# A change to a kernel

A Trainium2 kernel in raw Bass. Each change is traced through the code before it is run; then its result is given, and at the end why.

## The inputs

From the reference program:

~~~python
kernel_name = 'mk_conv_attn_hybrid_d2_conv_nchw384_987a26'
~~~

The reference program's inputs, by name, type and shape:

~~~text
x: float32 [4, 384, 32, 32]
L0_conv_w_qkv: float32 [384, 1152]
L0_conv_w_proj: float32 [384, 384]
L0_conv_b_proj: float32 [384]
L0_conv_table_q: float32 [8, 225, 48]
L0_conv_table_k: float32 [8, 225, 48]
L0_conv_table_v: float32 [8, 225, 48]
L1_attn_mem: float32 [64, 384]
L1_attn_qkv_w: float32 [384, 1152]
L1_attn_qkv_b: float32 [1152]
L1_attn_proj_w: float32 [384, 384]
L1_attn_proj_b: float32 [384]
L1_ffn_gate_w: float32 [384, 4]
L1_ffn_gate_b: float32 [4]
L1_ffn_w1: float32 [4, 384, 1536]
L1_ffn_b1: float32 [4, 1536]
L1_ffn_w2: float32 [4, 1536, 384]
L1_ffn_b2: float32 [4, 384]
~~~

## The kernel

This version passes the check below. Parts that the changes do not touch are left out, as marked.

~~~python
from contextlib import ExitStack
import concourse.bass as bass
from concourse import mybir
F32 = mybir.dt.float32
F32R = mybir.dt.float32r
ACT = mybir.ActivationFunctionType
ALU = mybir.AluOpType
AX_X = mybir.AxisListType.X
P = 128
B, C, HH, WW = 4, 384, 32, 32
N = HH * WW
T = B * N
# ... lines 13 to 15 left out
SPAN = 15
MAXD = 7
EXT = 2 * WW - 1
# ... lines 19 to 22 left out
CH_ROWS = [4, 4, 4, 3]
NCH = len(CH_ROWS)
GROUP = 12
ROWF = WW
# ... lines 27 to 32 left out
class Scope:
# ... lines 34 to 39 left out
    def sb(self, name, shape, dt=F32):
        return self.ctx.enter_context(self.nc.sbuf_tensor(name, shape, dt))
    def ps(self, name, shape, dt=F32):
        return self.ctx.enter_context(self.nc.psum_tensor(name, shape, dt))
    def sem(self, name):
        s = self.ctx.enter_context(self.nc.semaphore(name))
        self.sems.append(s)
        return s
# ... lines 48 to 51 left out
def norm_qkv(nc, x, w_qkv, tv, mhalf, qs, ks, vs, tve):
    with Scope(nc) as s:
# ... lines 54 to 64 left out
        pg = s.ps("pg", [P, 2, 512])
        pq = s.ps("pq", [P, 4, 512])
# ... lines 67 to 70 left out
        sums = s.sem("sums")
# ... lines 72 to 83 left out
        with nc.Block() as block:
            @block.sync
            def _(sp):
# ... lines 87 to 89 left out
                lo = WW - 1 - MAXD
                for h in range(HEADS):
                    sp.dma_start(tve[h, :, lo:lo + SPAN, :], tv[h]).then_inc(ext_out, 16)
                    sp.dma_start(tve[h, :, 0:lo, :], tv[h, :, 0:1, :].broadcast_to([SPAN, lo, HD])).then_inc(ext_out, 16)
                    sp.dma_start(tve[h, :, lo + SPAN:EXT, :],
                                 tv[h, :, SPAN - 1:SPAN, :].broadcast_to([SPAN, EXT - lo - SPAN, HD])).then_inc(ext_out, 16)
                for i, (part, m) in enumerate(PIECES):
# ... lines 97 to 109 left out
            def _(pool):
                pool.memset(grp[:], 1.0 / GROUP).then_inc(grp_step, 1)
                g3 = grp[:].rearrange("p (g r) -> p g r", r=4)
                pool.wait_ge(grp_step, 1)
                pool.affine_select(out=g3, in_=g3, compare_op=ALU.is_ge, fill=0.0, base=0,
                                   pattern=[[-4, 32], [0, 4]], channel_multiplier=1).then_inc(grp_step, 1)
                pool.wait_ge(grp_step, 2)
                pool.affine_select(out=g3, in_=g3, compare_op=ALU.is_ge, fill=0.0, base=3,
                                   pattern=[[4, 32], [0, 4]], channel_multiplier=-1).then_inc(grp_step, 1)
                pool.wait_ge(stat_step, 3 * CT * B + 5)
                pool.tensor_tensor(rstd[:], rstd[:], mhalf[:, 0:B], ALU.pow).then_inc(powed, 1)
            @block.vector
            def _(dve):
# ... lines 123 to 138 left out
                dve.tensor_tensor(dev[:], mv[:, :, :, 0], mean[:].rearrange("p (o b) -> p o b", o=1).broadcast_to([P, CT, B]),
# ... lines 140 to 145 left out
                dve.tensor_tensor(var[:], mv[:, :, :, 1], dev[:], ALU.add).then_inc(stat_step, 1)
                n += 1
                dve.wait_ge(sums, 2)
                dve.tensor_scalar(rstd[:], pg[:, 1, 0:B], 1e-5, None, ALU.add).then_inc(stat_step, 1)
# ... lines 150 to 154 left out
                for i, (part, m) in enumerate(PIECES):
# ... lines 156 to 168 left out
            def _(act):
                for i, (part, m) in enumerate(PIECES):
                    for nb in range(0, NB, 2):
                        j = i * NB + nb
                        act.wait_ge(prod, j + 1)
                        if i >= 2:
                            act.wait_ge(stored[i % 2], 16 * (i // 2))
                        act.activation(st[:, i % 2, nb * 512:(nb + 1) * 512], pq[0:PIECE, j % 4, :], ACT.Copy,
                                       scale=SCALE if part == 0 else 1.0).then_inc(copied_act, 1)
                for i in range(0, NV, 2):
                    act.wait_ge(prod, NQK + i + 1)
                    if i >= 16:
                        act.wait_ge(vstored[i // 8 % 2], 16 * (i // 16))
                    act.activation(vst[:, i // 8 % 2, i % 8, :], pq[:, (NQK + i) % 4, 0:C], ACT.Copy).then_inc(copied_act, 1)
            @block.tensor
            def _(pe):
# ... lines 185 to 194 left out
                def free(j):
                    if j >= 4:
                        pe.wait_ge(copied_dve if j % 2 else copied_act, (j - 4) // 2 + 1)
                for i, (part, m) in enumerate(PIECES):
                    for nb in range(NB):
                        j = i * NB + nb
                        pe.wait_ge(normed, min(CT * (nb // 2 + 1), CT * B))
                        free(j)
# ... lines 203 to 207 left out
                for i in range(NV):
                    free(NQK + i)
# ... lines 210 to 214 left out
def bias_tables(nc, tkq, qs, ks, us, ws):
    PER = 4
    with Scope(nc) as s:
        qk = s.sb("qk", [KP, 2, 2, B, HH, WW])
        tab = s.sb("tab", [HD, 2, 2, SPAN, SPAN])
        ext = s.sb("ext", [HD, 2, 2, SPAN, EXT])
        win = s.sb("win", [KP, 2, WW, P])
        st = [s.sb(f"bst{i}", [P, B * HH, WW]) for i in range(4)]
        win_dve = s.sem("win_dve")
        win_act = s.sem("win_act")
        pb = s.ps("pb", [P, 4, 4, P])
# ... lines 226 to 232 left out
        with nc.Block() as block:
            @block.vector
            def _(dve):
                dve.memset(qk[:].rearrange("p s a b y x -> p (s a b y x)"), 0.0)
                dve.memset(win[:].rearrange("p a x e -> p (a x e)"), 0.0)
        lo = WW - 1 - MAXD
        HU = 2 * NCH
        UNITS = [(which, c) for _ in range(PER) for c in range(NCH) for which in range(2)]
        def stores(which, c):
            return CH_ROWS[c] if which else 1
        def stored_before(u):
            return sum(stores(*UNITS[v]) for v in range(u % 4, u, 4))
        def window_of(u):
            which, c = UNITS[u]
            rows = CH_ROWS[c]
            src = ext[:, u // HU % 2, which, c * 4:c * 4 + rows, 0:WW]
            src = bass.AP(tensor=src.tensor, offset=src.offset, ap=[list(src.ap[0]), [1, WW], [EXT, rows], [1, WW]])
            return win[0:HD, u % 2, :, 0:rows * WW].rearrange("d x (r e) -> d x r e", r=rows), src
        def windows(eng, u, part):
# ... lines 252 to 258 left out
            else:
                eng.activation(dst[:, DVE_COLS:WW], src[:, DVE_COLS:WW], ACT.Copy).then_inc(win_act, 1)
        DVE_COLS = 20
        def evac(eng, odd):
            for u, (which, c) in enumerate(UNITS):
# ... lines 264 to 269 left out
                n = CH_ROWS[c] * 32
# ... lines 271 to 280 left out
        def extend(dve, i):
            k = i % 2
            dve.wait_ge(tab_in[k], 16 * (i // 2 + 1))
            for a, fac in ((0, 1.0), (1, SCALE)):
                dve.tensor_scalar(ext[0:HD, k, a, :, lo:lo + SPAN], tab[:, k, a], fac, None, ALU.mult).then_inc(extended, 1)
                dve.tensor_scalar(ext[0:HD, k, a, :, 0:lo], tab[:, k, a, :, 0:1].broadcast_to([HD, SPAN, lo]),
                                  fac, None, ALU.mult).then_inc(extended, 1)
                dve.tensor_scalar(ext[0:HD, k, a, :, lo + SPAN:EXT],
                                  tab[:, k, a, :, SPAN - 1:SPAN].broadcast_to([HD, SPAN, EXT - lo - SPAN]),
                                  fac, None, ALU.mult).then_inc(extended, 1)
        with nc.Fori(0, HEADS // PER) as turn:
            with nc.Block() as block:
                @block.sync
                def _(sp):
# ... lines 295 to 304 left out
                    for u, (which, c) in enumerate(UNITS):
# ... lines 306 to 308 left out
                        rows = CH_ROWS[c]
                        sp.wait_ge(copied_act, 4 * (u + 1))
                        sp.wait_ge(copied_dve, 4 * (u + 1))
                        if which == 0:
                            sp.dma_start(us[bass.ds(h, 1), :, 0:rows * 32, c, :].rearrange("h g p f -> p (h g) f"),
                                         st[u % 4][0:rows * 32].rearrange("p (g f) x -> p g (f x)", g=8)).then_inc(out[u % 4], 16)
                        else:
                            for r in range(rows):
# ... lines 317 to 321 left out
                def _(dve):
                    extend(dve, 0)
                    evac(dve, 1)
                @block.scalar
                def _(act):
                    evac(act, 0)
                @block.tensor
                def _(pe):
                    for u, (which, c) in enumerate(UNITS):
                        n = CH_ROWS[c] * 32
                        if u % HU == 0:
                            pe.wait_ge(qk_in[u // HU % 2], 32 * (u // HU // 2 + 1))
                        pe.wait_ge(win_dve, u + 1)
                        pe.wait_ge(win_act, u + 1)
                        for q in range(8):
                            j = u * 8 + q
                            if j >= 4:
                                pe.wait_ge(copied_dve if j % 2 else copied_act, (j - 4) // 2 + 1)
                            for i in range(4):
                                x = q * 4 + i
                                mov = qk[:, u // HU % 2, which, :, :, x]
                                if which == 0:
                                    mov = mov.rearrange("d b y -> d y b")
                                mm = pe.matmul(pb[0:n, j % 4, i, :], win[:, u % 2, WW - 1 - x, 0:n], mov, start=True, stop=True)
                            mm.then_inc(prod, 1)
            s.clear()
def attention(nc, ident, qs, ks, vs, us, ws, tve, os_):
    GR = 4
    NG = HH // GR
    HALF = HH // 2
    PADR = MAXD
    PRB = 3
    with Scope(nc) as s:
        kk = s.sb("kk", [KP, B, N])
        qg = s.sb("qg", [KP, 2, B, GR * WW])
        ug = s.sb("ug", [P, 2, NCH, GR * P])
        wt = s.sb("wt", [P, SPAN * HH, WW])
        vh = s.sb("vh", [P, T // P, HD])
        tvx = s.sb("tvx", [P, NCH, WW, HD])
        pr = s.sb("pr", [P, PRB * (HH + PADR) + PADR, WW])
        edge_lo = s.sb("edge_lo", [P, 2, 4, WW])
        edge_hi = s.sb("edge_hi", [P, 2, 3, WW])
# ... lines 364 to 371 stand in the diff
        ps = s.ps("ps_s", [P, 2, 2, 512])
        ptp = s.ps("ptp", [P, 2, 4, P])
        rtp = s.ps("rtp", [P, 4, P])
        po = s.ps("po", [P, 512])
        zeroed = s.sem("zeroed")
        v_in, tv_in = s.sem("v_in"), s.sem("tv_in")
        EARLY = [((1, SPAN), (0, 8), 14), ((1, SPAN), (8, 16), 22), ((SPAN - 1, SPAN), (16, HH), 25)]
        LATE = [((0, 1), (0, HH), MAXD), ((1, SPAN - 1), (16, 24), 10), ((1, SPAN - 1), (24, HH), 18)]
        late_in = [s.sem(f"late_in{i}") for i in range(len(LATE))]
        next_in = s.sem("next_in")
# ... lines 382 to 387 stand in the diff
        normed = s.sem("normed2")
        turned = s.sem("turned")
        turned_rel = s.sem("turned_rel")
        pt_copied = s.sem("pt_copied")
        rt_copied = s.sem("rt_copied")
        vprod = s.sem("vprod")
        o_step = s.sem("o_step")
        o_out = s.sem("o_out")
        def rows_of(y, a, b):
# ... lines 397 to 410 stand in the diff
            dst = wt[:].rearrange("p (a y) x -> p a (y x)", a=SPAN)[:, a0:a1, y0 * WW:y1 * WW]
            sp.dma_start(dst, ws[bass.ds(h, 1)].rearrange("h b x a f -> (h b x) a f")[:, a0:a1, y0 * WW:y1 * WW]
                         ).then_inc(done, 16)
        def load_keys(sp, h, done):
            sp.dma_start(kk[0:HD].rearrange("d b n -> d (b n)"),
                         ks[bass.ds(h, 1)].rearrange("h d n -> (h d) n")).then_inc(done, 16)
        def load_group(sp, h, g, done):
            sp.dma_start(qg[0:HD, g % 2], qs[bass.ds(h, 1)].rearrange("h d (b n) -> (h d) b n", b=B)[
                :, :, g * GR * WW:(g + 1) * GR * WW]).then_inc(done, 16)
            sp.dma_start(ug[:, g % 2, 0:3], us[bass.ds(h, 1), g, :, 0:3, :].rearrange("h p c f -> (h p) c f")).then_inc(done, 16)
            sp.dma_start(ug[0:96, g % 2, 3], us[bass.ds(h, 1), g, 0:96, 3, :].rearrange("h p f -> (h p) f")).then_inc(done, 16)
        NEXT_DMAS = len(EARLY) + 4
        with nc.Block() as block:
            @block.sync
            def _(sp):
                for part in EARLY:
                    load_table(sp, 0, part, next_in)
                sp.wait_ge(zeroed, 2)
                load_keys(sp, 0, next_in)
                load_group(sp, 0, 0, next_in)
                sp.wait_ge(next_in, 16 * NEXT_DMAS)
            @block.vector
            def _(dve):
# ... lines 434 to 445 stand in the diff
                @block.sync
                def _(sp):
                    load_table(sp, h, LATE[0], late_in[0])
                    load_group(sp, h, 1, grp_in[1])
                    sp.dma_start(vh[:], vs[:, :, bass.ds(h * HD, HD)]).then_inc(v_in, 16)
                    load_table(sp, h, LATE[1], late_in[1])
                    load_table(sp, h, LATE[2], late_in[2])
                    for c in range(NCH):
                        for r in range(CH_ROWS[c]):
# ... lines 455 to 461 stand in the diff
                    def early(i):
                        if not last:
                            sp.wait_ge(biased, EARLY[i][2] + 1)
                            load_table(sp, h + 1, EARLY[i], next_in)
                    for g in range(2, NG):
                        if g == 5:
                            early(0)
                        if g == HALF // GR + 2:
                            store(0)
                        if g == NG - 1:
                            early(1)
                        sp.wait_ge(scored, GR * (g - 1))
                        load_group(sp, h, g, grp_in[g % 2])
                    early(2)
                    if not last:
                        sp.wait_ge(scored, GR * (NG - 1))
                        load_group(sp, h + 1, 0, next_in)
                        sp.wait_ge(scored, HH)
# ... lines 480 to 485 left out
                def _(pe):
                    def scores(y):
                        g = y // GR
                        if y % GR == 0 and g >= 1:
                            pe.wait_ge(grp_in[g % 2], 48 * ((g + 1) // 2))
                        if y >= 2:
                            pe.wait_ge(biased, y - 1)
                        for half in range(2):
                            for b in range(B):
# ... lines 495 to 516 stand in the diff
                        pe.wait_ge(normed, y + 1)
                        for i in range(2):
                            if y >= 1:
                                pe.wait_ge(pt_copied, 2 * y - 1 + i)
                            for k in range(4):
                                r0 = PADR + (i * 4 + k) * 4
                                mm = pe.matmul(ptp[:, i, k, :], rows_of(y, r0, r0 + 4), ident[:], start=True,
                                               stop=True, is_transpose=True)
                            mm.then_inc(turned, 1)
                        if y >= 1:
                            pe.wait_ge(rt_copied, y)
                        for c, rows in enumerate((edge_lo[:, y % 2], rows_of(y, y + 4, y + 8),
                                                  rows_of(y, y + 8, y + 12), edge_hi[:, y % 2])):
                            n = CH_ROWS[c] * 32
                            mm = pe.matmul(rtp[0:n, c, :], rows, ident[:], start=True, stop=True, is_transpose=True)
                        mm.then_inc(turned_rel, 1)
# ... lines 533 to 539 stand in the diff
                        free(n)
                        for pair in range(B // 2):
                            for k in range(8):
                                for odd in range(2):
# ... lines 544 to 549 stand in the diff
                        if half == 0:
                            pe.wait_ge(tv_in, 16 * SPAN)
                        for q in range(2):
                            free(n + q)
                            for i in range(8):
                                for c in range(NCH):
                                    rows = CH_ROWS[c] * 32
                                    for odd in range(2):
                                        x = q * 16 + 2 * i + odd
                                        mov = rt[0:rows, c].rearrange("p y (b x) -> p y b x", b=B)[:, :, :, x]
                                        mm = pe.matmul(po[odd * 64:odd * 64 + HD, i * 64:(i + 1) * 64],
# ... lines 561 to 573 stand in the diff
                            n += 2
                        if t >= 0:
# ... lines 576 to 581 stand in the diff
                        dve.wait_ge(scored, y + 1)
                        if y >= PRB:
                            dve.wait_ge(turned_rel, y - PRB + 1)
# ... lines 585 to 595 stand in the diff
                            ins = dve.tensor_tensor_reduce(
                                rows_of(y, PADR + a, PADR + b),
                                ps[:, y % 2].rearrange("p a f -> p (a f)")[:, a * 32:b * 32].rearrange("p (y x) -> p y x", x=WW),
                                tabl, -1.0, nmax[:, y % 2, i - 1:i] if i else BIG, ALU.add, ALU.min,
                                nmax[:, y % 2, i:i + 1])
                            ins.then_inc(biased if i == NSP[y] - 1 else bias_step, 1)
                    def normalise(y):
                        dve.wait_ge(exped, y + 1)
                        dve.reciprocal(rinv[:, y % 2:y % 2 + 1], rsum[:, y % 2:y % 2 + 1]).then_inc(norm_step, 1)
                        dve.wait_ge(norm_step, 2 * y + 1)
                        dve.tensor_scalar(rows_of(y, PADR, PADR + HH), rows_of(y, PADR, PADR + HH),
                                          rinv[:, y % 2:y % 2 + 1], None, ALU.mult).then_inc(norm_step, 1)
                        dve.wait_ge(norm_step, 2 * y + 2)
                        if y >= 2:
                            dve.wait_ge(turned_rel, y - 1)
                        dve.tensor_reduce(edge_lo[:, y % 2, 0, :], rows_of(y, 0, y + 1).rearrange("p y x -> p x y"),
                                          AX_X, ALU.add)
                        dve.tensor_copy(edge_lo[:, y % 2, 1:4, :], rows_of(y, y + 1, y + 4))
                        dve.tensor_reduce(edge_hi[:, y % 2, 2, :],
# ... lines 615 to 621 stand in the diff
                        y0 = g * GR % HALF
# ... lines 623 to 628 stand in the diff
                            dve.wait_ge(vprod, n + q + 1)
                            dve.wait_ge(o_step, n + q)
                            for odd in range(2):
                                o = oh[:, :, :, q * 16 + odd:(q + 1) * 16:2].rearrange("d b y x -> d x y b")
# ... lines 633 to 643 stand in the diff
                            n += 2
                        if y < HH:
                            bias(y)
                        if 1 <= y <= HH:
                            normalise(y - 1)
                    out_values(NG - 1, n)
                    out_table(n + 1)
                @block.scalar
                def _(act):
                    for y in range(HH + 1):
                        if y < HH:
# ... lines 655 to 657 left out
                            act.activation(rows_of(y, PADR, PADR + HH), rows_of(y, PADR, PADR + HH), ACT.Exp,
# ... lines 659 to 663 left out
                        for i in range(2):
                            act.wait_ge(turned, 2 * t + i + 1)
                            act.activation(pt[:, i * 4:(i + 1) * 4, t % GR, :], ptp[:, i], ACT.Copy).then_inc(pt_copied, 1)
                        act.wait_ge(turned_rel, t + 1)
                        act.activation(rt[:, 0:3, t % HALF, :], rtp[:, 0:3], ACT.Copy)
                        act.activation(rt[0:96, 3, t % HALF, :], rtp[0:96, 3], ACT.Copy).then_inc(rt_copied, 1)
# ... lines 670 to 673 left out
def skewed(src):
    row = list(src.ap[-2])[0]
    return bass.AP(tensor=src.tensor, offset=src.offset, ap=[[row, WW], [row, WW], [1, HD]])
def layer_norm(dve, step, n, powed, m, x, bst, bmv, rstd, xn):
# ... lines 678 to 681 left out
    dve.tensor_scalar(rstd, bmv[:, 1:2], 1e-5, None, ALU.add).then_inc(step, 1)
    dve.wait_ge(powed, m + 1)
    dve.tensor_scalar(xn, x, bmv[:, 0:1], rstd, ALU.subtract, ALU.mult).then_inc(step, 1)
def window(nc, xt, w_proj0, b_proj0, mem_t, mem, qkv_w, qkv_b, qkb, proj_w, proj_b, ident, mhalf, os_, x2):
# ... lines 686 to 688 left out
    with Scope(nc) as s:
# ... lines 690 to 715 left out
        pm = s.ps("pm", [P, 2, 512])
        pqk = s.ps("pqk", [P, 2, 512])
        psc = s.ps("psc", [P, 2, 2, KEYS])
        ptr = s.ps("ptr", [P, 2, 4, P])
# ... lines 720 to 748 left out
        with nc.Block() as block:
            @block.vector
            def _(dve):
                dve.memset(wqk[:].rearrange("p t a h e -> p (t a h e)"), 0.0).then_inc(zer, 1)
                dve.memset(wp1[:].rearrange("p t c -> p (t c)"), 0.0).then_inc(zer, 1)
                dve.memset(vp[:].rearrange("p t c -> p (t c)"), 0.0).then_inc(zer, 1)
                dve.memset(kb[:, NT // 2:NT].rearrange("p t h k -> p (t h k)"), 0.0).then_inc(zer, 1)
                dve.wait_ge(wl, 16 * LOADS)
                dve.tensor_scalar(bqk[:, 0], bqk[:, 0], SCALE, None, ALU.mult)
            @block.gpsimd
            def _(pool):
                pool.memset(kb[:, 0:NT // 2].rearrange("p t h k -> p (t h k)"), 0.0).then_inc(kb_zer, 1)
                pool.memset(qt[:].rearrange("p h n -> p (h n)"), 0.0)
                pool.memset(yt[:].rearrange("p h n -> p (h n)"), 0.0)
                pool.memset(mask[:].rearrange("p a k -> p (a k)"), 0.0).then_inc(msk, 1)
                pool.wait_ge(msk, 1)
                pool.affine_select(out=mask[:, 0, MEM:MEM + WIN], in_=mask[:, 0, MEM:MEM + WIN], compare_op=ALU.is_ge,
                                   fill=MASKED, base=0, pattern=[[1, WIN]], channel_multiplier=-1)
                pool.memset(mask[:, 1, MEM:MEM + WIN], MASKED)
                for a in range(2):
                    m = mask[:, a, MEM + WIN:KEYS]
                    pool.affine_select(out=m, in_=m, compare_op=ALU.is_ge, fill=MASKED, base=0,
                                       pattern=[[-1, P]], channel_multiplier=1).then_inc(msk, 1)
                    pool.wait_ge(msk, 2 + 2 * a)
                    pool.affine_select(out=m, in_=m, compare_op=ALU.is_ge, fill=MASKED, base=WIN,
                                       pattern=[[1, P]], channel_multiplier=-1).then_inc(msk, 1)
            @block.sync
            def _(sp):
# ... lines 777 to 780 left out
                load(brow[:, 0], b_proj0.rearrange("(o n) -> o n", o=1).broadcast_to([P, C]))
                load(brow[:, 1], qkv_b[2 * C:3 * C].rearrange("(o n) -> o n", o=1).broadcast_to([P, C]))
                load(brow[:, 2], proj_b.rearrange("(o n) -> o n", o=1).broadcast_to([P, C]))
# ... lines 784 to 799 left out
        with nc.Block() as block:
            @block.scalar
            def _(act):
                for t in range(4):
                    act.activation(kb[0:HD, 2 * t + 1, :, 0:MEM], kb[0:HD, 2 * t, :, 0:MEM], ACT.Copy)
                for t, u in ((1, 0), (3, 2), (5, 4)):
                    act.activation(vp[0:MEM, t], vp[0:MEM, u], ACT.Copy)
            @block.vector
            def _(dve):
                for t, u in ((6, 4), (7, 4)):
                    dve.tensor_copy(vp[0:MEM, t], vp[0:MEM, u])
        def turn_xn(pe, t):
# ... lines 812 to 814 left out
            for c in range(CT):
                mm = pe.matmul(ptr[:, t % 2, c, :], xn[:, t % 2, c * P:(c + 1) * P], ident[:], start=True, stop=True,
                               is_transpose=True)
            mm.then_inc(xn_turned, 1)
        QK = [(half, a, hp) for half in range(2) for a in range(2) for hp in range(HEADS // 2)]
        EARLY = len(QK) // 2
        def project_qk(pe, j):
            half, a, hp = QK[j]
# ... lines 823 to 825 left out
            for c in range(CT):
                mm = pe.matmul(pqk[:, j % 2, :], wqk[:, c, a, 2 * hp:2 * hp + 2].rearrange("p h e -> p (h e)"),
                               xnt[:, c, half * 512:(half + 1) * 512], start=(c == 0), stop=(c == CT - 1))
# ... lines 829 to 847 left out
        def turn_probs(pe, u):
            pe.wait_ge(scaled, u + 1)
            for k in range(4):
                if k % 2 == 0 and u >= 1:
                    pe.wait_ge(p_copied, 2 * (u - 1) + k // 2 + 1)
                for c in range(2):
                    mm = pe.matmul(ptr[:, k // 2, k % 2 * 2 + c, :], pr[:, u % 3, k, c * P:(c + 1) * P], ident[:],
                                   start=True, stop=True, is_transpose=True)
# ... lines 856 to 878 left out
        with nc.Fori(0, B) as b:
            with nc.Block() as block:
                @block.sync
                def _(sp):
                    for t in range(NT):
                        if t >= 2:
                            sp.wait_ge(proj0, t - 1)
                            sp.wait_ge(f_step, 5 * (t - 2) + 1)
                        tok = bass.ds(b * N + t * P, P)
                        sp.dma_start(oin[:, t % 2], os_.rearrange("(c p) n -> p c n", p=P)[:, :, tok]).then_inc(tile_in[t % 2], 16)
                        sp.dma_start(xin[:, t % 2], xt[tok, :]).then_inc(tile_in[t % 2], 16)
                    for t in range(NT):
                        sp.wait_ge(x2_added, t + 1)
                        sp.dma_start(x2[bass.ds(b * N + t * P, P), :], x1[:, t]).then_inc(x2_out, 16)
                    sp.wait_ge(x2_out, 16 * NT)
                @block.gpsimd
                def _(pool):
                    def bias(t):
                        pool.wait_ge(tile_in[t % 2], 32 * (t // 2 + 1))
                        pool.tensor_tensor(xin[:, t % 2], xin[:, t % 2], brow[:, 0], ALU.add).then_inc(xb_added, 1)
                    bias(0)
                    for t in range(NT):
                        if t + 1 < NT:
                            bias(t + 1)
                        pool.wait_ge(f_step, 5 * t + 4)
                        pool.tensor_tensor(rstd[:], rstd[:], mhalf[:, 0:1], ALU.pow).then_inc(powed, 1)
                @block.tensor
                def _(pe):
# ... lines 907 to 938 left out
                def _(dve):
                    def add_v(t):
                        dve.wait_ge(v_done, t + 1)
                        if t + 1 < NT:
                            dve.tensor_tensor(vp[WIN:P, t + 1], pqk[WIN:P, t % 2, 0:C], brow[WIN:P, 1], ALU.add)
                        dve.tensor_tensor(vv[:, t], pqk[:, t % 2, 0:C], brow[:, 1], ALU.add).then_inc(v_added, 1)
                    n = 0
                    for t in range(NT):
                        dve.wait_ge(proj0, t + 1)
                        dve.wait_ge(xb_added, t + 1)
                        dve.tensor_tensor(x1[:, t], pm[:, t % 2, 0:C], xin[:, t % 2], ALU.add).then_inc(f_step, 1)
# ... lines 950 to 958 left out
                    def copy_qk(j):
                        half, a, hp = QK[j]
# ... lines 961 to 963 left out
                        if a == 0:
                            dve.tensor_scalar(qt[0:HD, h, half * 512:(half + 1) * 512], src, SCALE, bqk[:, 0, h:h + 1],
                                              ALU.mult, ALU.add).then_inc(qk_dve, 1)
                        else:
                            s4 = src.rearrange("d (t k) -> d t k", k=P)
                            m = 4 if half == 0 else 3
                            dve.tensor_scalar(kb[0:HD, half * 4 + 1:half * 4 + 1 + m, h, MEM:MEM + WIN], s4[:, 0:m, WIN:P],
                                              bqk[:, 1, h:h + 1], None, ALU.add)
                            dve.tensor_scalar(kb[0:HD, half * 4:half * 4 + 4, h, MEM + WIN:KEYS], s4,
                                              bqk[:, 1, h:h + 1], None, ALU.add).then_inc(qk_dve, 1)
                    for j in range(EARLY):
                        copy_qk(j)
                    def divide(u):
# ... lines 977 to 979 left out
                        dve.tensor_tensor(pr[:, u % 3], pr[:, u % 3],
                                          rinv[:, u % 2].rearrange("p (h o) -> p h o", o=1).broadcast_to([P, 4, KEYS]),
                                          ALU.mult).then_inc(scaled, 1)
                    def residual(t):
                        dve.wait_ge(proj1, t + 1)
                        dve.tensor_tensor(x1[:, t], pm[:, 1, 0:C], x1[:, t], ALU.add).then_inc(x2_half, 1)
                        dve.wait_ge(x2_half, t + 1)
                        dve.tensor_tensor(x1[:, t], x1[:, t], brow[:, 2], ALU.add).then_inc(x2_added, 1)
                    for u in range(U + 5):
                        if u < U:
                            t, q = divmod(u, 2)
                            for k in range(4):
# ... lines 992 to 994 left out
                                dve.tensor_tensor_reduce(pr[:, u % 3, k, :], psc[:, k // 2, k % 2, :], mask[:, 1 if t == 0 else 0],
                                                         -1.0, BIG, ALU.add, ALU.min, nmax[:, u % 2, k:k + 1]).then_inc(masked, 1)
# ... lines 997 to 1003 left out
                def _(act):
# ... lines 1005 to 1007 left out
                    def copy_qk(j):
                        half, a, hp = QK[j]
# ... lines 1010 to 1049 left out
def experts(nc, x2, gate_w, gate_b, w1, b1, w2, b2, ident, mhalf, xns, out):
# ... lines 1051 to 1058 left out
    with Scope(nc) as s:
# ... lines 1060 to 1109 left out
        with nc.Block() as block:
            @block.sync
            def _(sp):
                sp.dma_start(gw[:], gate_w.rearrange("(t p) n -> p t n", p=P)).then_inc(wl, 16)
                sp.dma_start(gb[:], gate_b.rearrange("(o n) -> o n", o=1).broadcast_to([P, EXPERTS])).then_inc(wl, 16)
                for i in range(NB):
                    sp.dma_start(acc[:, i * TT:(i + 1) * TT], x2[i * TB:(i + 1) * TB, :].rearrange("(t p) c -> p t c", p=P)
                                 ).then_inc(x_in[i], 16)
                for i in range(NB):
                    sp.wait_ge(copied, TT * (i + 1))
                    sp.dma_start(xns[i], xs[:, i % 2].rearrange("p t n -> p (t n)")).then_inc(xn_out[i % 2], 16)
                for i in range(2):
                    sp.wait_ge(xn_out[i], 16 * NB // 2)
            @block.gpsimd
            def _(pool):
                pool.memset(tri[:].rearrange("p j e -> p (j e)"), 1.0).then_inc(tri_step, 1)
                pool.wait_ge(tri_step, 1)
                pool.affine_select(out=tri[:], in_=tri[:], compare_op=ALU.is_gt, fill=0.0, base=0,
                                   pattern=[[-1, EXPERTS], [1, EXPERTS]], channel_multiplier=0).then_inc(tri_step, 1)
                for i in range(NB):
                    pool.wait_ge(ln, LN_STEPS * i + 2 * TT + 1)
                    pool.tensor_tensor(rstd[:], rstd[:], mhalf[:, 0:TT], ALU.pow).then_inc(powed, 1)
            @block.tensor
            def _(pe):
# ... lines 1134 to 1154 left out
            def _(act):
                for t in range(NTT):
                    i, k = divmod(t, TT)
                    src = pd[:, t % 2, 0:C].rearrange("p (c n) -> p c n", c=CT)
                    act.wait_ge(turned, t + 1)
                    if i >= 2 and k == 0:
                        act.wait_ge(xn_out[i % 2], 16 * (i // 2))
                        act.wait_ge(g_done, TT * (i - 1))
                    act.activation(xs[:, i % 2, :, k * P:(k + 1) * P], src, ACT.Copy).then_inc(copied, 1)
                act.wait_ge(g_step, 3)
                act.activation(g[:], g[:], ACT.Exp).then_inc(g_exp, 1)
            @block.vector
            def _(dve):
                for i in range(NB):
# ... lines 1169 to 1178 left out
                    dve.tensor_scalar(rstd[:], bmv[:, :, 1], 1e-5, None, ALU.add).then_inc(ln, 1)
# ... lines 1180 to 1187 left out
                def step(ins):
                    ins.then_inc(g_step, 1)
# ... lines 1190 to 1219 left out
        def expert(e, last):
            with nc.Block() as block:
                @block.sync
                def _(sp):
# ... lines 1224 to 1241 left out
                    sp.dma_start(b2e[:], b2[one, :].broadcast_to([P, C])).then_inc(b_in, 16)
# ... lines 1243 to 1253 left out
                def _(pool):
                    def split_x(i):
                        pool.wait_ge(x_hi, i + 1)
                        pool.tensor_tensor(xb[:, i % 2, LO], xs[:, i % 2], xb[:, i % 2, HI].bitcast(F32),
                                           ALU.subtract).then_inc(x_lo, 1)
                    split_x(0)
                    for m in range(HT):
                        pool.wait_ge(w_hi, m + 1)
                        pool.tensor_tensor(wr[:, LO, m], stage[:, m % RING], wr[:, HI, m].bitcast(F32),
                                           ALU.subtract).then_inc(w_lo, 1)
                    for i in range(1, NB):
                        split_x(i)
                @block.tensor
                def _(pe):
                    def first(j):
# ... lines 1269 to 1299 left out
                def _(act):
                    act.wait_ge(b_in, 32)
                    for j in range(NJ):
                        act.wait_ge(up, j + 1)
                        if j >= RING:
                            act.wait_ge(h_lo, j - RING + 1)
                        act.activation(hs[:, j % RING], pu[:, j % RING, :], ACT.Gelu, bias=b1e[:, j % HT:j % HT + 1]
                                       ).then_inc(gelu, 1)
                @block.vector
                def _(dve):
# ... lines 1310 to 1317 left out
                    def biases(i):
                        for t in range(i * TT, (i + 1) * TT):
                            dve.scalar_tensor_tensor(out=acc[:, t], in0=b2e[:], scalar=ge[:, t:t + 1], in1=acc[:, t],
                                                     op0=ALU.mult, op1=ALU.add).then_inc(summed, 1)
                    def sums(i):
                        dve.wait_ge(down, HT * (i + 1))
                        for t in range(TT):
                            dve.wait_ge(summed, 2 * TT * i + t + 1)
                            dve.scalar_tensor_tensor(out=acc[:, i * TT + t], in0=pd[:, t, 0:C],
                                                     scalar=ge[:, i * TT + t:i * TT + t + 1],
                                                     in1=acc[:, i * TT + t], op0=ALU.mult, op1=ALU.add).then_inc(summed, 1)
# ... lines 1329 to 1356 left out
def build(nc, a):
# ... lines 1358 to 1367 left out
    with Scope(nc) as s:
        ident = s.sb("ident", [P, P])
        mhalf = s.sb("mhalf", [P, B])
        ident_step = s.sem("ident_step")
        with nc.Block() as block:
            @block.gpsimd
            def _(pool):
                pool.memset(mhalf[:], -0.5)
                pool.memset(ident[:], 1.0).then_inc(ident_step, 1)
                pool.wait_ge(ident_step, 1)
                pool.affine_select(out=ident[:], in_=ident[:], compare_op=ALU.is_equal, fill=0.0, base=0,
                                   pattern=[[-1, P]], channel_multiplier=1)
# ... lines 1380 to 1418 left out
~~~

## The check

Each version is built for the chip and then run in the instruction-level simulator with its race detector on. The run must end, and the outputs must be finite and agree with the reference within bounds. A version can fail by a data race, a semaphore race, a deadlock, NaN or inf, wrong values, a read of memory that it has not written, or a refusal by the build. The simulator fills memory that was never written with NaN and refuses most reads of bytes that still belong to an earlier tile. The race detector takes semaphore waits and drains, with what follows from them, as order. Queue order serves between TensorE's matmuls and transposes, except in the row-tile case below; on another engine it does not order a compute instruction's write after an earlier compute instruction's read, whatever the distance. It also counts as data races, when nothing orders them, two engines on one PSUM bank and 32-partition quadrant, reads included; two matmuls from different row tiles of one tiling mode into one bank and quadrant; and two Pool instructions in which different Q7 cores both read or both write the same 16 partitions, the cores being counted from each operand's start partition. A wait on an engine's compute instruction covers its earlier compute instructions. Most reads of SBUF or PSUM bytes last written under another tensor's name are refused, padding included.

## Change 1, to the kernel above

~~~diff
--- before.py
+++ after.py
@@ -364,8 +364,9 @@
         pt = s.sb("pt", [P, 8, GR, P])
         rt = s.sb("rt", [P, NCH, HALF, P])
         oh = s.sb("oh", [HD, B, HALF, WW])
-        strip_lo = s.sb("strip_lo", [P, HH - 4, WW])
-        strip_hi = s.sb("strip_hi", [P, HH - 5, WW])
+        pick4 = s.sb("pick4", [P, 12, WW])
+        pick3 = s.sb("pick3", [P, 12, WW])
+        uf = s.sb("uf", [P, 2, GR, 2, WW])
         nmax = s.sb("nmax", [P, 2, 3])
         rsum = s.sb("rsum", [P, 2])
         rinv = s.sb("rinv", [P, 2])
@@ -382,6 +383,7 @@
         grp_in = [s.sem(f"grp_in{i}") for i in range(2)]
         scored = s.sem("scored")
         biased = s.sem("biased")
+        far_added = s.sem("far_added")
         bias_step = s.sem("bias_step")
         exped = s.sem("exped")
         norm_step = s.sem("norm_step")
@@ -397,14 +399,14 @@
             r = y % PRB * (HH + PADR)
             return pr[:, r + a:r + b, :]
         def spans(y):
-            out = []
-            if y - MAXD >= 0:
-                out.append((0, y - MAXD + 1, None, 0))
-            a, b = max(0, y - MAXD + 1), min(HH, y + MAXD)
-            out.append((a, b, a - y + MAXD, 1))
-            if y + MAXD < HH:
-                out.append((y + MAXD, HH, None, SPAN - 1))
+            out = [(max(0, y - MAXD), min(HH, y + MAXD + 1), False)]
+            if y > MAXD:
+                out.insert(0, (0, y - MAXD, True))
+            if y + MAXD + 1 < HH:
+                out.append((y + MAXD + 1, HH, True))
             return out
+        def far_ready(g):
+            return g + 1 + (2 if g - 1 > HALF // GR else 0)
         NSP = [len(spans(y)) for y in range(HH)]
         def load_table(sp, h, part, done):
             (a0, a1), (y0, y1), _ = part
@@ -434,12 +436,10 @@
                 dve.memset(kk[:].rearrange("p b n -> p (b n)"), 0.0).then_inc(zeroed, 1)
                 dve.memset(qg[:].rearrange("p a b n -> p (a b n)"), 0.0).then_inc(zeroed, 1)
                 dve.memset(pr[:].rearrange("p y x -> p (y x)"), 0.0)
-                for i in range(HH - 4):
-                    k = max(0, i - (HH - 8))
-                    dve.tensor_copy(strip_lo[:, i, :], ident[:, k * 32:(k + 1) * 32])
-                for i in range(HH - 5):
-                    k = min(i, 2)
-                    dve.tensor_copy(strip_hi[:, i, :], ident[:, k * 32:(k + 1) * 32])
+                for pick, rows in ((pick4, 4), (pick3, 3)):
+                    dve.memset(pick[:, 0:4, :], 0.0)
+                    dve.memset(pick[:, 4 + rows:12, :], 0.0)
+                    dve.tensor_copy(pick[:, 4:4 + rows, :], ident[:, 0:rows * 32].rearrange("p (r x) -> p r x", x=WW))
         s.clear()
         def head(h, last):
             with nc.Block() as block:
@@ -455,7 +455,7 @@
                             src = tve[bass.ds(h, 1), c * 4 + r].rearrange("h e d -> (h e) d")
                             sp.dma_start(tvx[r * 32:(r + 1) * 32, c], skewed(src)).then_inc(tv_in, 16)
                     def store(half):
-                        sp.wait_ge(o_step, (half + 1) * (NG // 2 + 2))
+                        sp.wait_ge(o_step, 2 + (half + 1) * (NG // 2 + 2))
                         sp.dma_start(os_[bass.ds(h * HD, HD)].rearrange("c (b n) -> c b n", b=B)[
                             :, :, half * HALF * WW:(half + 1) * HALF * WW],
                             oh[:].rearrange("d b y x -> d b (y x)")).then_inc(o_out, 16)
@@ -495,22 +495,19 @@
                                 pe.matmul(ps[b * 32:(b + 1) * 32, y % 2, half, :],
                                           qg[:, g % 2, b, y % GR * WW:(y % GR + 1) * WW],
                                           kk[:, b, half * 512:(half + 1) * 512],
-                                          start=True, stop=False, skip_group_check=True)
-                        for c, (a, b, strip, off, n) in enumerate([
-                                (0, y - 3, strip_lo, HH - 4 - (y - 3), P),
-                                (y - 3, y + 1, None, 0, P),
-                                (y + 1, y + 5, None, 0, P),
-                                (y + 5, HH, strip_hi, 0, 96)]):
-                            lo, hi = max(a, 0), min(b, HH)
-                            for p0, p1 in ((lo, min(hi, 16)), (max(lo, 16), hi)):
-                                if p0 >= p1:
+                                          start=True, stop=True, skip_group_check=True)
+                        for c in range(NCH):
+                            first = y - MAXD + 4 * c
+                            pick = pick4 if CH_ROWS[c] == 4 else pick3
+                            for half in range(2):
+                                r0, r1 = max(first, half * HALF), min(first + CH_ROWS[c], (half + 1) * HALF)
+                                if r0 >= r1:
                                     continue
-                                if strip is None:
-                                    mov = ident[0:n, (p0 - a) * 32:(p1 - a) * 32]
-                                else:
-                                    mov = strip[0:n, off + p0 - a:off + p1 - a, :]
-                                mm = pe.matmul(ps[:, y % 2, p0 // 16, p0 % 16 * 32:(p0 % 16 + p1 - p0) * 32],
-                                               ug[0:n, g % 2, c, y % GR * P:(y % GR + 1) * P], mov,
+                                base = min(max(first, half * HALF), (half + 1) * HALF - 4)
+                                n = CH_ROWS[c] * 32
+                                mm = pe.matmul(ps[:, y % 2, half, (base - half * HALF) * WW:(base - half * HALF + 4) * WW],
+                                               ug[0:n, g % 2, c, y % GR * P:(y % GR + 1) * P],
+                                               pick[0:n, 4 + base - first:8 + base - first, :],
                                                start=False, stop=True, skip_group_check=True)
                         mm.then_inc(scored, 1)
                     def turn(y):
@@ -533,7 +530,16 @@
                     def free(n):
                         if n >= 1:
                             pe.wait_ge(o_step, n)
-                    def values(g, n):
+                    def turn_far(g):
+                        if g >= 1:
+                            pe.wait_ge(grp_in[g % 2], 48 * ((g + 1) // 2))
+                        for i in range(GR):
+                            for far, (p0, c) in enumerate(((0, 0), (64, 3))):
+                                col = 256 + (i * 2 + far) * WW
+                                mm = pe.matmul(po[:, col:col + WW], ug[p0:p0 + WW, g % 2, c, i * P:(i + 1) * P],
+                                               ident[p0:p0 + WW, p0:p0 + WW], start=True, stop=True, is_transpose=True)
+                        return mm
+                    def values(g, n, far=False):
                         pe.wait_ge(pt_copied, 2 * GR * (g + 1))
                         if g == 0:
                             pe.wait_ge(v_in, 16)
@@ -544,6 +550,8 @@
                                     b = 2 * pair + odd
                                     mm = pe.matmul(po[odd * 64:odd * 64 + HD, pair * P:(pair + 1) * P], vh[:, b * 8 + k, :],
                                                    pt[:, k, :, b * 32:(b + 1) * 32], start=(k == 0), stop=(k == 7))
+                        if far:
+                            mm = turn_far(g + 2)
                         mm.then_inc(vprod, 1)
                     def table_values(half, n):
                         pe.wait_ge(rt_copied, HALF * (half + 1))
@@ -561,13 +569,18 @@
                                                        tvx[0:rows, c, WW - 1 - x, :], mov,
                                                        start=(c == 0), stop=(c == NCH - 1))
                             mm.then_inc(vprod, 1)
-                    n = 0
+                    turn_far(0).then_inc(vprod, 1)
+                    n = 1
                     for y in range(HH + 2):
                         if y < HH:
                             scores(y)
                         t = y - 2
-                        if t > 0 and t % GR == 0:
-                            values(t // GR - 1, n)
+                        if t == 0:
+                            free(n)
+                            turn_far(1).then_inc(vprod, 1)
+                            n += 1
+                        elif t > 0 and t % GR == 0:
+                            values(t // GR - 1, n, t // GR + 1 < NG)
                             n += 1
                         if t == HALF:
                             table_values(0, n)
@@ -576,6 +589,24 @@
                             turn(t)
                     values(NG - 1, n)
                     table_values(1, n + 1)
+                @block.gpsimd
+                def _(pool):
+                    for y in range(HH):
+                        g = y // GR
+                        if y % GR == 0:
+                            pool.wait_ge(o_step, far_ready(g))
+                        if y == LATE[0][2] + 1:
+                            pool.wait_ge(late_in[0], 16)
+                        if y >= PRB:
+                            pool.wait_ge(turned_rel, y - PRB + 1)
+                        far = [sp for sp in spans(y) if sp[2]]
+                        for i, (a, b, _) in enumerate(far):
+                            row = 0 if a == 0 and y > MAXD else SPAN - 1
+                            ins = pool.tensor_tensor(
+                                rows_of(y, PADR + a, PADR + b), wt[:, row * HH + a:row * HH + b, :],
+                                uf[:, g % 2, y % GR, 1 if row else 0, :].rearrange("p (o x) -> p o x", o=1).broadcast_to([P, b - a, WW]),
+                                ALU.add)
+                        ins.then_inc(far_added, 1)
                 @block.vector
                 def _(dve):
                     def bias(y):
@@ -585,11 +616,12 @@
                         for i, (_, _, tile) in enumerate(LATE):
                             if y == tile:
                                 dve.wait_ge(late_in[i], 16)
-                        for i, (a, b, r, row) in enumerate(spans(y)):
-                            if r is None:
-                                tabl = wt[:, row * HH + a:row * HH + b, :]
+                        dve.wait_ge(far_added, y + 1)
+                        for i, (a, b, far) in enumerate(spans(y)):
+                            if far:
+                                tabl = rows_of(y, PADR + a, PADR + b)
                             else:
-                                r0 = r * HH + a
+                                r0 = (a - y + MAXD) * HH + a
                                 tabl = wt[:, r0:r0 + (b - a - 1) * (HH + 1) + 1:HH + 1, :]
                             if i:
                                 dve.wait_ge(bias_step, sum(k - 1 for k in NSP[:y]) + i)
@@ -615,7 +647,9 @@
                                           rows_of(y, y + 2 * PADR, HH + 2 * PADR).rearrange("p y x -> p x y"),
                                           AX_X, ALU.add)
                         dve.tensor_copy(edge_hi[:, y % 2, 0:2, :], rows_of(y, y + 12, y + 14)).then_inc(normed, 1)
-                    def out_values(g, n):
+                    def copy_far(g):
+                        return dve.tensor_copy(uf[:, g % 2], po[:, 256:512].rearrange("p (i f x) -> p i f x", i=GR, f=2))
+                    def out_values(g, n, far=False):
                         dve.wait_ge(vprod, n + 1)
                         if g == NG // 2:
                             dve.wait_ge(o_out, 16)
@@ -623,6 +657,8 @@
                         for odd in range(2):
                             ins = dve.tensor_copy(oh[:, odd:B:2, y0:y0 + GR, :],
                                                   po[odd * 64:odd * 64 + HD, 0:2 * P].rearrange("d (b y x) -> d b y x", b=2, y=GR))
+                        if far:
+                            ins = copy_far(g + 2)
                         ins.then_inc(o_step, 1)
                     def out_table(n):
                         for q in range(2):
@@ -633,11 +669,17 @@
                                 ins = dve.tensor_tensor(o, po[odd * 64:odd * 64 + HD].rearrange("d (x y b) -> d x y b", x=8, b=B), o,
                                                         ALU.add)
                             ins.then_inc(o_step, 1)
-                    n = 0
+                    dve.wait_ge(vprod, 1)
+                    copy_far(0).then_inc(o_step, 1)
+                    n = 1
                     for y in range(HH + 2):
                         t = y - 2
-                        if t > 0 and t % GR == 0:
-                            out_values(t // GR - 1, n)
+                        if t == 0:
+                            dve.wait_ge(vprod, n + 1)
+                            copy_far(1).then_inc(o_step, 1)
+                            n += 1
+                        elif t > 0 and t % GR == 0:
+                            out_values(t // GR - 1, n, t // GR + 1 < NG)
                             n += 1
                         if t == HALF:
                             out_table(n)
~~~

### Trace

1. Hunks in order.
- Buffers: `strip_lo`/`strip_hi` go. `pick4`, `pick3` [P,12,32] and `uf` [P,2,4,2,32] come in SBUF.
- Semaphore `far_added` is added.
- `spans` returns one near span and up to two far spans. `far_ready` gives `o_step` thresholds.
- Setup block: `pick4`/`pick3` are filled from zero and `ident`.
- `store` waits for two more counts of `o_step`.
- `scores`: closes with `stop=True`, then adds four-row windows through `pick` into `ps`.
- PE: `turn_far` transposes two 32-partition slices of `ug` into `po` columns 256:512. `values` and the loop call it, and `vprod` gains two early counts.
- Pool: a new block adds `wt` and `uf` into `pr`.
- DVE: `bias` waits for `far_added`, `copy_far` moves `po` to `uf`, and `n` starts at 1.

2. Do the `pick` slices stay in bounds? `base - first` is at most 3, since `max(first, half * HALF)` must lie below `first + rows`. It is at least -3, when `first` is the last row of a half and `base` is `hi-4`. The slices therefore run from 1:5 to 7:11, inside 12 rows. For y=0, c=1: first=-3, r0=0, r1=1, base=0, slice 7:11, so row 7 is the last identity row and 8 to 10 are zero. For y=31, c=0: first=24, base=24, slice 4:8. All 12 rows are written: 0:4, `4 + rows:12`, and the copy between them. Neighbouring rows get an added zero. In bounds and written.

3. Accumulation in `ps`: each score matmul with `start=True` writes all 512 columns of its quadrant, so every bit is set before the `start=False` matmuls over 128 partitions. The Trainium skill (PSUM) says that `last_mm` behaves like flag 0, so `stop=True` changes no data. `mm` is always bound, because chunk c=1 covers rows y-3 to y and so always has row y.

4. `spans`. y=0: near (0,8), far (8,32). y=8: far (0,1), near (1,16), far (16,32). y=31: far (0,24), near (24,32). Every y has a far span, as y>7 or y<24 holds, so `ins` is bound in the Pool loop. The near index `(a - y + MAXD) * HH + a` gives row 0 at a=y-7, and the last is row 14 at y+7. At y=7 the near span needs table row 0, and DVE waits for `late_in[0]` at that y. Pool first needs row 0 at y=8 and waits at `LATE[0][2] + 1`, which is 8. Row 14 comes through all three `EARLY` parts. Their reload waits on `biased`, and `biased` follows `far_added`, so Pool's reads are covered.

5. Counts on `o_step`. Copies 0 and 1 make 2. Values at t=4,8,12,16 make 6, the two table steps at t=16 make 8, and t=20 makes 9. `far_ready(0)`=1, `far_ready(2)`=3, `far_ready(5)`=6, `far_ready(6)`=7+2=9, `far_ready(7)`=10, as at t=24. `store(0)` waits for 2+6=8 and `store(1)` for 14. The final total is 2+8+4=14. PE and DVE advance `n` alike. They agree.

6. Could a wait cycle form? `turn_far(6)` is issued at y=22 and needs group 6, which `sp` loads after `store(0)` at `o_step` 8 (reached at y=18) and `scored` 20. `turn_far(7)` at y=26 needs `biased` 23 and `scored` 24, both met by then. `copy_far(g)` is issued at DVE's y=4g-2, ahead of `bias(4g)`. No cycle is found.

7. Reuse of `uf` and `pr`. `copy_far(g+2)` runs at y=4g+6, after DVE's waits in `bias(4g+5)` on `far_added`, and Pool's reads of group g end at y=4g+3. Pool writes `rows_of(y)` after `turned_rel` reaches y-2, which follows row y-3's normalise and turns. Pool operands are all SBUF, and `uf` is read on its own partitions. Closed by `dve.wait_ge(far_added, y + 1)` and the `turned_rel` wait.

8. `po` between PE and DVE: `free(n)` precedes each later write, and `vprod` precedes each copy. The initial `turn_far(0)` has no earlier user within the head. PE against DVE is ordered there.

9. `turn_far` among PE instructions. For i=0, far=0: stationary `ug[0:32, 0, 0, 0:128]`, moving `ident[0:32, 0:32]`, output `po[:, 256:288]`. For far=1: `ug[64:96, 0, 3, 0:128]`, `ident[64:96, 64:96]`, output `po[:, 288:320]`. Shapes suit a transpose: [32,128] becomes [128,32], and both operands begin at the same partition. Eight instructions alternate p0=0 and p0=64.

10. Which array tile does each use? Both contract over 32 partitions. The Trainium skill (TensorE) says that the row position follows the start partition of `lhsT`/`rhs` in SBUF, so these are row tiles (0,0) and (64,0) of one 32-row mode, each with 128 output columns. `po` is `[P, 512]` fp32, that is 2 KiB per partition and one bank. Every transpose writes all four quadrants of it. Consecutive instructions thus come from different row tiles into one bank and quadrant.

11. Does anything order them? Between the matmuls of the inner loop there is no wait and no increment. Only the returned `mm` gets `vprod`. Queue order serves TensorE except across row tiles, so it does not close this. Disjoint columns do not help: the Trainium skill (PSUM) states that two TensorE writes from different row tiles of one mode into one bank × quadrant collide. The older transposes start at partition 0 of `edge_lo`, `pr` and `edge_hi`, and the new `pick` matmuls use `ug[0:n]` with n 128 or 96, so they do not share this pattern. `odd * 64` in `values` moves the output partition, a column position. The finding stands.

12. Where is it met first? `turn_far(0).then_inc(vprod, 1)` is the first PE work in the printed part of the first head, before any `scores`. It needs no particular schedule, as all eight transposes are always there. It recurs for every group.

13. Weighing: bounds, counts, table loads and buffer reuse hold in the printed lines. The certain fault is the pair p0=0 and p0=64 in `turn_far` writing bank `po` unordered, so the forecast is a data race reported as a PSUM bank conflict between row tiles. The remaining doubt is how the detector classes a 32-row transpose with a 128-wide output.

Verdict before the run: it fails with a data race (chance of passing: 6 in 100).

### Result

The version failed with a data race.

~~~text
PsumBankConflict: PSUM bank conflict (core 0): PE WRITE(po) and the earlier PE WRITE(po) both use PSUM bank 7, partitions 0-31, and nothing orders them: the earlier instruction is PE instruction #2343 and engine PE is only synchronized with PE instructions through #2342. PSUM collision: two Tensor Engine matmuls from different row tiles (stationary operands at SBUF partitions 0 and 64, tiling mode 32x128) write the same PSUM bank quadrant (partitions 0-127 and 0-127) without ordering. The PE array runs different row tiles of one tiling mode concurrently; on trn2 this is NRT error 1004 (PSUM_COLLISION) at 4 or more fp32 columns per matmul and silently wrong sums at 1-2 columns.
Prior Instruction I-4179 :  PE Matmult out=[dt.float32@po_set+256:[[512, 128], [1, 32]]] in=[dt.float32@ident_set:[[128, 32], [1, 32]], dt.float32@ug_set:[[4096, 32], [1, 128]]] start_tensor_calc=True stop_tensor_calc=True is_transpose=True tile_size=(32, 128) tile_position=(0, 0) 
Current Instruction I-4180 :  PE Matmult out=[dt.float32@po_set+288:[[512, 128], [1, 32]]] in=[dt.float32@ident_set+8256:[[128, 32], [1, 32]], dt.float32@ug_set+263680:[[4096, 32], [1, 128]]] start_tensor_calc=True stop_tensor_calc=True is_transpose=True tile_size=(32, 128) tile_position=(64, 0) 
~~~

## Trying a fix

Steps 9 to 11 of the trace found it. The earlier write at `po` offset 256 and the later one at 288 are the `p0` 0 and 64 transposes of `turn_far(0)`, row tiles (0, 0) and (64, 0) in mode 32x128. Both need one row tile, so contractions should start at partition 0 and `ident` columns should pick the row.

~~~diff
--- before.py
+++ after.py
@@ -535,8 +535,8 @@
                             pe.wait_ge(grp_in[g % 2], 48 * ((g + 1) // 2))
                         for i in range(GR):
-                            for far, (p0, c) in enumerate(((0, 0), (64, 3))):
+                            for far, (p0, c, n) in enumerate(((0, 0, P), (64, 3, 96))):
                                 col = 256 + (i * 2 + far) * WW
-                                mm = pe.matmul(po[:, col:col + WW], ug[p0:p0 + WW, g % 2, c, i * P:(i + 1) * P],
-                                               ident[p0:p0 + WW, p0:p0 + WW], start=True, stop=True, is_transpose=True)
+                                mm = pe.matmul(po[:, col:col + WW], ug[0:n, g % 2, c, i * P:(i + 1) * P],
+                                               ident[0:n, p0:p0 + WW], start=True, stop=True)
                         return mm
                     def values(g, n, far=False):
~~~

Both operands now start at partition 0 and contract over 128 or 96 partitions, the pair that `scores` already issues into one bank. Columns `p0:p0 + WW` of `ident` select the same 32 rows, and `load_group` writes every partition read, so no NaN enters. The plain matmul drops `is_transpose`, since the moving operand is no longer square. Counts stay as they were. The risk left is a fault in the new Pool or DVE work that the early stop hid. Chance of passing: 85 in 100.

The patched version passed the check.

The run confirms that both transfers from `ug` to `po`, now matmuls contracting from partition 0, pass with the new Pool and DVE work in place; the patched version was not run on a chip. The patch cures the fault and adds no wait. It gives up the pure transpose: each output sums 128 or 96 products, so the other rows of `ug` must be finite, as zero times inf or NaN gives NaN.

## Why change 1 failed

The deciding rule is in the Trainium skill (PSUM): row tiles of one tiling mode may not write one bank and quadrant unordered, whichever columns they take. Before the change the printed matmuls with `ug` as stationary operand all started at partition 0, so queue order was enough for them.

The fault is one that a chip meets. The skill and the message give error 1004 at 4 or more columns, and these write 32; not run on a chip.

The trace in hindsight. The forecast was right, and steps 9 to 11 decided it.

The doubt in step 13, how a 32-row transpose with a 128-wide output is classed, is settled by the tiling mode that the message names. Step 12 speaks only of the printed part of the head. The patched version keeps the other lines of the change, and the simulator reported no second fault in it.

To carry over. When a change adds TensorE transposes or matmuls over fewer than 128 partitions, list the start partition of each operand. Where two in one tiling mode differ and write the same PSUM bank and quadrant, look for a completion wait between them, as different columns and queue order do not help.
